# A change to a kernel

A Trainium2 kernel in raw Bass. Each change is traced through the code before it is run; then its result is given, and at the end why.

## The inputs

The reference program's inputs, by name, type and shape:

~~~text
x: float32 [6250, 256]
src: int32 [200000]
dst: int32 [200000]
L0_gnn_Wk: float32 [256, 256]
L0_gnn_bk: float32 [256]
L0_gnn_Wq: float32 [256, 256]
L0_gnn_bq: float32 [256]
L0_gnn_Wv: float32 [256, 256]
L0_gnn_bv: float32 [256]
L0_gnn_Wa: float32 [256, 256]
L0_gnn_ba: float32 [256]
L0_gnn_rel_att: float32 [8, 32, 32]
L0_gnn_rel_msg: float32 [8, 32, 32]
L0_gnn_rel_pri: float32 [8]
L0_gnn_skip: float32 []
L0_mix_kln_weight: float32 [8, 1, 32]
L0_mix_kln_bias: float32 [8, 1, 32]
L0_mix_vln_weight: float32 [8, 1, 32]
L0_mix_vln_bias: float32 [8, 1, 32]
L0_ffn_Wg: float32 [256, 8]
L0_ffn_bg: float32 [8]
L0_ffn_W1: float32 [8, 256, 1024]
L0_ffn_b1: float32 [8, 1024]
L0_ffn_W2: float32 [8, 1024, 256]
L0_ffn_b2: float32 [8, 256]
~~~

## The kernel

This version passes the check below. Parts that the changes do not touch are left out, as marked.

~~~python
from contextlib import ExitStack
import concourse.bass as bass
from concourse import mybir
F32 = mybir.dt.float32
I32 = mybir.dt.int32
U32 = mybir.dt.uint32
ALU = mybir.AluOpType
ACT = mybir.ActivationFunctionType
X = mybir.AxisListType.X
P = 128
N = 6250
E = 200000
D = 256
H = 8
DK = D // H
HALVES = D // P
NT = 50
RT = -(-N // P)
NP = NT * P
SLOTS = 8
GROUPS = 8
FAST = SLOTS * GROUPS
UNROLL = 3
BLOCKS = 13
EROWS = BLOCKS * P
SCHED = 512
SKIP = 65536.0
PASSES = -(-RT * GROUPS // UNROLL)
NEG = -1.0e30
LN_EPS = 1e-5
NE = 8
HID = 1024
HC = HID // P
TOK = 2 * P
PJ = 9
ATT = 30
SPL = 12
FFN = 12
def bcast(ap, dims):
    return ap.to_broadcast(dims)
def build(nc, a, out):
    kvd = nc.dram_tensor("kv_table", (NP, 2 * D), F32, kind="Internal").ap()
    xntd = nc.dram_tensor("xn_transposed", (NT, P, D), F32, kind="Internal").ap()
    aggd = nc.dram_tensor("aggregated", (NT, P, D), F32, kind="Internal").ap()
    rpd = nc.dram_tensor("row_pointers", ((NT + 1) * P, 1), I32, kind="Internal").ap()
    schedd = nc.dram_tensor("schedule", (SCHED, 2), I32, kind="Internal").ap()
    with ExitStack() as root:
        root.enter_context(nc.allow_non_contiguous_dma(reason="columns of a few thousand entries, once"))
        def sb(ctx, name, shape, dt=F32):
            return ctx.enter_context(nc.sbuf_tensor(name, shape, dt))
        def pb(ctx, name, shape, dt=F32):
            return ctx.enter_context(nc.psum_tensor(name, shape, dt))
        def sem(name):
            return root.enter_context(nc.semaphore(name))
        ident = sb(root, "ident", [P, P])
        ones = sb(root, "ones", [P, P])
        a_fold = sb(root, "a_fold", [P, HALVES, D])
        mix_w = sb(root, "mix_w", [P, HALVES, P])
        aba = sb(root, "aba", [P, D])
        small = sb(root, "small", [P, 16])
        alpha = small[:, 0:1]
        two_minus_alpha = small[:, 1:2]
        eps_ln = small[:, 2:3]
        zero_col = small[:, 3:4]
        valid = sb(root, "valid", [P, NT])
        att = ExitStack()
        qtab = sb(att, "qtab", [P, NT, D])
        start_f = sb(att, "start_f", [P, NT])
        deg_f = sb(att, "deg_f", [P, NT])
        counts = sb(att, "counts", [1, 4], I32)
        over_n = sb(att, "over_n", [1, 2 * NT], I32)
        sched = sb(att, "sched", [1, 2 * SCHED], I32)
        idx_tab = sb(att, "idx_tab", [P, NT * FAST], I32)
        neg_tab = sb(att, "neg_tab", [P, NT * FAST])
        pro = ExitStack()
        wq = sb(pro, "wq", [P, HALVES, D])
        wkv = sb(pro, "wkv", [P, HALVES, 2 * D])
        bias = sb(pro, "bias", [P, 3 * D])
        kln_wc = sb(pro, "kln_wc", [P, HALVES])
        kln_bc = sb(pro, "kln_bc", [P, HALVES])
        vln_wb = sb(pro, "vln_wb", [P, D])
        vln_bb = sb(pro, "vln_bb", [P, D])
        head_mask = sb(pro, "head_mask", [P, P])
        pre = ExitStack()
        w_raw = sb(pre, "w_raw", [P, 4, HALVES, D])
        b_col = sb(pre, "b_col", [P, 4, HALVES])
        rel = sb(pre, "rel", [P, 2, HALVES, P])
        pri = sb(pre, "pri", [P, HALVES])
        qdiag = sb(pre, "qdiag", [P, HALVES, P])
        adiag = sb(pre, "adiag", [P, P])
        first = sb(pre, "first", [P, BLOCKS], I32)
        first_f = sb(pre, "first_f", [P, BLOCKS])
        spread = sb(pre, "spread", [P, EROWS])
        firsts = sb(pre, "firsts", [P, EROWS])
        junk = sb(pre, "junk", [P, EROWS])
        node_i = sb(pre, "node_i", [P, NT], I32)
        node_f = sb(pre, "node_f", [P, NT])
        coarse = sb(pre, "coarse", [P, NT])
        block_f = sb(pre, "block_f", [P, NT])
        block_i = sb(pre, "block_i", [P, NT], I32)
        rows = sb(pre, "rows", [P, NT, P], I32)
        fine = sb(pre, "fine", [P, NT])
        start_i = sb(pre, "start_i", [P, NT + 1], I32)
        end_i = sb(pre, "end_i", [P, NT], I32)
        end_f = sb(pre, "end_f", [P, NT])
        slot_i = sb(pre, "slot_i", [P, FAST], I32)
        slot_f = sb(pre, "slot_f", [P, FAST])
        fpos_i = sb(pre, "fpos_i", [P, SCHED // P], I32)
        fpos = sb(pre, "fpos", [P, SCHED // P])
        window = sb(pre, "window", [P, NT, FAST], I32)
        upto = sb(pre, "upto", [NT, NT])
        tmax = sb(pre, "tmax", [NT, 1])
        tint = sb(pre, "tint", [NT, 2], I32)
        tng = sb(pre, "tng", [NT, 4])
        gend = sb(pre, "gend", [P, NT])
        grow = sb(pre, "grow", [P, NT])
        orow = sb(pre, "orow", [P, 2 * NT])
        sch_f = sb(pre, "sch_f", [P, SCHED // P, 4])
        sch_i = sb(pre, "sch_i", [P, SCHED // P, 2], I32)
        k3_i = sb(pre, "k3_i", [1, SCHED], I32)
        k3_f = sb(pre, "k3_f", [1, SCHED])
        cnt_f = sb(pre, "cnt_f", [1, 4])
        pre_ps = ExitStack()
        ps_first = pb(pre_ps, "ps_first", [P, 4, 512])
        ps_w = pb(pre_ps, "ps_w", [P, 3, 512])
        ps_small = pb(pre_ps, "ps_small", [P, 512])
        pre_ps.close()
        pre.close()
        prj = ExitStack()
        xt = sb(prj, "xt", [P, 2, D])
        st6 = sb(prj, "st6", [P, 2, 6])
        mv = sb(prj, "mv", [P, 2, 2])
        rstd = sb(prj, "rstd", [P, 2, 1])
        xn = sb(prj, "xn", [P, 2, D])
        hsum = sb(prj, "hsum", [P, 2, H])
        hss = sb(prj, "hss", [P, 2, H])
        hr = sb(prj, "hr", [P, 2, H])
        xc = sb(prj, "xc", [P, 2, D])
        sq = sb(prj, "sq", [P, 2, D])
        nh = sb(prj, "nh", [P, 2, D])
        xnt = sb(prj, "xnt", [P, 2, HALVES, P])
        kvst = sb(prj, "kvst", [P, 2, 2 * D])
        zeros = sb(prj, "zeros", [P, 512])
        s_col = sb(prj, "s_col", [P, HALVES])
        t_col = sb(prj, "t_col", [P, HALVES])
        mtmp = sb(prj, "mtmp", [P, 4, P])
        prj_ps = ExitStack()
        ps_t = pb(prj_ps, "ps_t", [P, 2, 512])
        ps_q = pb(prj_ps, "ps_q", [P, 2, 512])
        ps_kv = pb(prj_ps, "ps_kv", [P, 2, 512])
        ps_g = pb(prj_ps, "ps_g", [P, 512])
        prj_ps.close()
        prj.close()
        pro.close()
        acc = sb(att, "acc", [P, NT, D])
        m_tab = sb(att, "m_tab", [P, NT, H])
        z_tab = sb(att, "z_tab", [P, NT, H])
        kv = [sb(att, f"kv{k}", [P, SLOTS, 2 * D]) for k in range(UNROLL)]
        idx = [sb(att, f"idx{k}", [P, SLOTS], I32) for k in range(UNROLL)]
        prod = sb(att, "prod", [P, SLOTS * D])
        ex = [sb(att, f"ex{k}", [P, (SLOTS + 1) * H]) for k in range(UNROLL)]
        hmax = [sb(att, f"hmax{k}", [P, H]) for k in range(UNROLL)]
        mnew = [sb(att, f"mnew{k}", [P, H]) for k in range(UNROLL)]
        zsum = [sb(att, f"zsum{k}", [P, H]) for k in range(UNROLL)]
        o_pos = sb(att, "o_pos", [P, 2])
        o_posi = sb(att, "o_posi", [P, 1], I32)
        o_win = sb(att, "o_win", [P, SLOTS], I32)
        o_msk = sb(att, "o_msk", [P, 2, SLOTS])
        iota8 = sb(att, "iota8", [P, SLOTS])
        att_ps = ExitStack()
        ps_sum = [pb(att_ps, f"ps_sum{k}", [P, 512]) for k in range(UNROLL)]
        att_ps.close()
        att.close()
        w1 = sb(root, "w1", [P, NE, HALVES, HID])
        w2 = sb(root, "w2", [P, NE, HC, D])
        wg = sb(root, "wg", [P, HALVES, NE])
        b1 = sb(root, "b1", [P, NE * HC])
        b1r = sb(root, "b1r", [NE * HC, P])
        b2 = sb(root, "b2", [NE, D])
        bgb = sb(root, "bgb", [P, NE])
        iotae = sb(root, "iotae", [P, NE])
        fx = sb(root, "fx", [P, 2, D])
        fxnt = sb(root, "fxnt", [P, 2, HALVES, P])
        fagg = sb(root, "fagg", [P, 2, D])
        faggt = sb(root, "faggt", [P, 2, HALVES, P])
        x2 = sb(root, "x2", [P, 2, D])
        x3 = sb(root, "x3", [P, 2, D])
        x3t = sb(root, "x3t", [P, HALVES, TOK])
        fst = sb(root, "fst", [P, 2, 6])
        fmv = sb(root, "fmv", [P, 2, 2])
        frs = sb(root, "frs", [P, 2, 1])
        lg = sb(root, "lg", [P, 2, NE])
        top = sb(root, "top", [P, 2, 8])
        topi = sb(root, "topi", [P, 2, 8], U32)
        topf = sb(root, "topf", [P, 2, 8])
        gw = sb(root, "gw", [P, 2, 4])
        wd = sb(root, "wd", [P, 2, NE])
        wd2 = sb(root, "wd2", [P, 2, NE])
        wdt = sb(root, "wdt", [NE, 2, P])
        hid = sb(root, "hid", [P, 2, HC, TOK])
        ffn_ps = ExitStack()
        ps_h = pb(ffn_ps, "ps_h", [P, 4, 2, TOK])
        ps_y = pb(ffn_ps, "ps_y", [P, 2, 2, D])
        ps_a = pb(ffn_ps, "ps_a", [P, 2, D])
        ps_b = pb(ffn_ps, "ps_b", [P, 512])
        names = """pool_const w_in small_in first_in dve_pre dve_prj dve_att dve_pjl dve_attl dve_spt dve_spl dve_ffl ffn_step dve_step act_pre pe_pre
            block_ready rows_in start_ready start_out end_in window_in sched_ready sched_out sched_in prep_done
            tables_ready pool_step pool_ready
            xnt_ready kvst_ready st_free xnt_out kv_out x2_free x_in0 x_in1 x_free var_ready std_ready xn_ready xt_ps hss_ready hstd_ready
            nh_ready proj_ps gram_ps x_loaded prj_stored gram_done mix_ready
            o_idx o_winin o_kvidx o_gath o_sready o_pready o_vready o_sum att_done agg_out agg_ready left
            w_ffn w_ffns fx_in fagg_in fxn_in agt_ps agt_sb res_ps var2 std2 x3_ready x3_ps x3_sb gate_ps gate_d gate_e gate_n wd_ready wdt_ps wdt_sb
            b2_ps h_ps h_sb y_ps y_used out_ready outd in_free b1_ps ffn_const""".split()
        S = {n: sem(n) for n in names}
        idx_ready = [sem(f"idx_ready{k}") for k in range(UNROLL)]
        kv_free = [sem(f"kv_free{k}") for k in range(UNROLL)]
        gathered = [sem(f"gathered{k}") for k in range(UNROLL)]
        s_ready = [sem(f"s_ready{k}") for k in range(UNROLL)]
        p_ready = [sem(f"p_ready{k}") for k in range(UNROLL)]
        v_ready = [sem(f"v_ready{k}") for k in range(UNROLL)]
        summed = [sem(f"summed{k}") for k in range(UNROLL)]
        def chain(eng, s, i=0, per=0, first=0):
            n = [0]
            def link(ins, carry=False):
                n[0] += 1
                ins.then_inc(s, 1)
                eng.wait_ge(s, i * per + first + n[0])
                if carry:
                    eng.sem_inc(S["dve_step"], 1)
            link.n = n
            return link
# ... lines 232 to 234 left out
        def gather(pool, dst_ap, table, idx_ap, bound, s):
            pool.indirect_dma_start(out=dst_ap, out_offset=None, in_=table,
                                    in_offset=bass.IndirectOffsetOnAxis(ap=idx_ap, axis=0),
                                    bounds_check=bound, oob_is_err=False).then_inc(s, 16)
        def pool_wait(pool, s, value):
            pool.wait_ge(s, value)
            pool.sem_inc(S["pool_step"], 1)
# ... lines 242 to 289 left out
            def load(i):
                sp.dma_start(fagg[:, :, :], aggd[bass.ds(2 * i, 2)].rearrange("t p f -> p t f")).then_inc(S["fx_in"], 16)
                sp.dma_start(fxnt[:, :, :, :], xntd[bass.ds(2 * i, 2)].rearrange("t p (c f) -> p t c f", c=HALVES))\
                    .then_inc(S["fx_in"], 16)
                sp.dma_start(fx[:, :, :], a["x"][bass.ds(2 * i * P, TOK), :].rearrange("(t p) f -> p t f", p=P))\
                    .then_inc(S["fx_in"], 16)
            def store(i):
                sp.wait_ge(S["out_ready"], i + 1)
                sp.dma_start(out[bass.ds(2 * i * P, TOK), :].rearrange("(t p) f -> p t f", p=P), x2[:, :, :])\
                    .then_inc(S["outd"], 16)
                sp.wait_ge(S["outd"], 16 * i + 16)
                sp.sem_inc(S["x2_free"], 1)
# ... lines 302 to 309 left out
        def _(pool):
# ... lines 311 to 352 left out
            for s in range(SLOTS):
                g.memset(iota8[:, s:s + 1], float(s)).then_inc(S["pool_ready"], 1)
            pool.wait_ge(S["tables_ready"], 1)
            passes = pool.value_load(counts[0:1, 0:1], min_val=1, max_val=PASSES)
# ... lines 357 to 491 left out
                def up(e):
                    for q in range(HC // 2):
                        pe.wait_ge(S["h_sb"], 32 * i + 4 * e + q + 1)
                        for j in range(2):
                            c0 = (2 * q + j) * P
                            for c in range(HALVES):
                                ins = mm(ps_h[:, q, j, :], w1[:, e, c, c0:c0 + P], x3t[:, c, :],
                                         start=(c == 0), stop=(c == HALVES - 1), skip_group_check=True)
                        ins.then_inc(S["h_ps"], 1)
                def down(e):
                    pe.wait_ge(S["h_sb"], 32 * i + 4 * (e + 1) + 4)
                    pe.wait_ge(S["y_used"], 8 * i + e + 1)
                    for b in range(2):
                        for c in range(HC):
                            ins = mm(ps_y[:, e % 2, b, :], hid[:, e % 2, c, b * P:(b + 1) * P], w2[:, e, c, :],
                                     start=(c == 0), stop=(c == HC - 1))
                    ins.then_inc(S["y_ps"], 1)
# ... lines 509 to 579 left out
        def _(dve):
# ... lines 581 to 600 left out
            ts(adiag[:, :], ident[:, :], alpha, None, ALU.mult).then_inc(S["dve_pre"], 1)
            dve.wait_ge(S["pe_pre"], 3)
            v.tensor_copy(wq[:, :, :], ps_w[:, 0, :].rearrange("p (c n) -> p c n", c=HALVES))
            v.tensor_copy(wkv[:, :, 0:D], ps_w[:, 1, :].rearrange("p (c n) -> p c n", c=HALVES))
            v.tensor_copy(wkv[:, :, D:2 * D], ps_w[:, 2, :].rearrange("p (c n) -> p c n", c=HALVES))
            v.tensor_copy(a_fold[:, :, :], ps_small[:, :].rearrange("p (c n) -> p c n", c=HALVES)).then_inc(S["dve_pre"], 1)
            dve.wait_ge(S["pe_pre"], 4)
            link(v.tensor_copy(bias[:, :].rearrange("p (a n) -> p a n", a=3), ps_w[:, :, 0:D]))
            for c in range(4):
                w = min(512, EROWS - 512 * c)
                ins = v.tensor_copy(firsts[:, 512 * c:512 * c + w], ps_first[:, c, 0:w])
            link(ins)
            link(v.tensor_copy(node_f[:, :], node_i[:, :]))
            with dve.Fori(0, NT) as t:
                ts(junk[:, :], firsts[:, :], node_f[:, bass.ds(t, 1)], 0.0, ALU.is_lt, ALU.add,
                   accum_out=coarse[:, bass.ds(t, 1)]).then_inc(S["dve_att"], 1)
                dve.wait_ge(S["dve_att"], t + 1)
            link(ts(block_f[:, :], coarse[:, :], -1.0, 0.0, ALU.add, ALU.max))
            v.tensor_copy(block_i[:, :], block_f[:, :]).then_inc(S["block_ready"], 1)
            dve.wait_ge(S["rows_in"], 16 * NT)
            with dve.Fori(0, NT) as t:
                ts(junk[:, 0:P], rows[:, bass.ds(t, 1), :].rearrange("p a c -> p (a c)"), node_f[:, bass.ds(t, 1)], 0.0,
                   ALU.is_lt, ALU.add, accum_out=fine[:, bass.ds(t, 1)]).then_inc(S["dve_att"], 1)
                dve.wait_ge(S["dve_att"], NT + t + 1)
            link(stt(start_f[:, :], block_f[:, :], float(P), fine[:, :], ALU.mult, ALU.add))
            v.tensor_copy(start_i[:, 0:NT], start_f[:, :]).then_inc(S["start_ready"], 1)
            dve.wait_ge(S["end_in"], 16)
            link(v.tensor_copy(end_f[:, :], end_i[:, :]))
            link(tt(deg_f[:, :], end_f[:, :], start_f[:, :], ALU.subtract))
            ts(valid[:, :], deg_f[:, :], 0.5, None, ALU.is_gt).then_inc(S["dve_pre"], 1)
            dve.wait_ge(S["pe_pre"], 5)
            link(red(tmax[:, :], ps_small[0:NT, 0:P], X, ALU.max))
            link(ts(tint[:, 0:1], tmax[:, :], float(SLOTS - 1), None, ALU.add))
            link(ts(tint[:, 1:2], tint[:, 0:1], 3, None, ALU.logical_shift_right))
            link(v.tensor_copy(tng[:, 2:3], tint[:, 1:2]))
            link(ts(tng[:, 0:1], tng[:, 2:3], 1.0, float(GROUPS), ALU.max, ALU.min))
            link(ts(tng[:, 3:4], tng[:, 2:3], -float(GROUPS), 0.0, ALU.add, ALU.max))
            ts(tng[:, 1:2], tng[:, 3:4], 1.0, None, ALU.max).then_inc(S["dve_pre"], 1)
            dve.wait_ge(S["pe_pre"], 6)
            v.tensor_copy(gend[:, :], ps_small[:, 128:128 + NT])
            v.tensor_copy(grow[:, :], ps_small[:, 192:192 + NT])
            v.tensor_copy(orow[:, 0:NT], ps_small[:, 256:256 + NT])
            link(v.tensor_copy(orow[:, NT:2 * NT], ps_small[:, 320:320 + NT]))
            v.tensor_copy(over_n[:, 0:NT], orow[0:1, NT:2 * NT])
            link(tt(over_n[:, NT:2 * NT], orow[0:1, 0:NT], orow[0:1, NT:2 * NT], ALU.subtract))
            link(v.tensor_copy(fpos[:, :], fpos_i[:, :]))
            for c in range(SCHED // P):
                link(ts(junk[:, 0:RT], gend[:, 0:RT], fpos[:, c:c + 1], 0.0, ALU.is_le, ALU.add,
                        accum_out=sch_f[:, c, 0:1]))
                link(stt(junk[:, 0:RT], gend[:, 0:RT], fpos[:, c:c + 1], grow[:, 0:RT], ALU.is_le, ALU.mult,
                         accum_out=sch_f[:, c, 1:2]))
                link(tt(sch_f[:, c, 2:3], fpos[:, c:c + 1], sch_f[:, c, 1:2], ALU.subtract))
            link(ts(sch_f[:, :, 2], sch_f[:, :, 2], float(GROUPS - 1), None, ALU.min))
            link(stt(sch_f[:, :, 3], sch_f[:, :, 0], float(GROUPS), sch_f[:, :, 2], ALU.mult, ALU.add))
            v.tensor_copy(sch_i[:, :, 0], sch_f[:, :, 0])
            v.tensor_copy(sch_i[:, :, 1], sch_f[:, :, 3]).then_inc(S["sched_ready"], 1)
            link(v.tensor_copy(k3_f[:, :], k3_i[:, :]))
            link(ts(junk[0:1, 0:SCHED], k3_f[:, :], gend[0:1, RT - 1:RT], 0.0, ALU.is_lt, ALU.add, accum_out=cnt_f[:, 0:1]))
            link(ts(cnt_f[:, 1:2], ps_small[0:1, 384:385], 0.5, None, ALU.is_gt))
            link(v.tensor_copy(counts[:, 0:2], cnt_f[:, 0:2]))
            link(v.tensor_copy(slot_f[:, :], slot_i[:, :]))
            neg3 = neg_tab[:, :].rearrange("p (t s) -> p t s", t=NT)
            link(tt(neg3, bcast(slot_f[:, :].unsqueeze(1), [P, NT, FAST]), bcast(deg_f[:, :].unsqueeze(2), [P, NT, FAST]),
                    ALU.is_ge))
            dve.wait_ge(S["window_in"], 16 * NT)
            link(stt(idx_tab[:, :], neg_tab[:, :], SKIP, window[:, :, :].rearrange("p t s -> p (t s)"), ALU.mult, ALU.add))
            link(ts(neg_tab[:, :], neg_tab[:, :], NEG, None, ALU.mult))
            dve.wait_ge(S["sched_in"], 16)
            link(v.memset(zeros[:, :], 0.0))
            dve.sem_inc(S["x_free"], 1)
            dve.sem_inc(S["prep_done"], 1)
            pairs = range(2)
            with dve.Fori(0, NT // 2) as i:
                pl = chain(dve, S["dve_pjl"], i, PJ)
                for b in pairs:
                    dve.wait_ge(S[f"x_in{b}"], 16 * i + 16)
                    ins = v.bn_stats(st6[:, b, :], xt[:, b, :])
                pl(ins, carry=True)
                for b in pairs:
                    v.bn_aggr(mv[:, b, :], st6[:, b, :]).then_inc(S["var_ready"], 1)
                for b in pairs:
                    dve.wait_ge(S["std_ready"], 2 * i + b + 1)
                    pl(v.reciprocal(rstd[:, b, :], rstd[:, b, :]))
                    dve.wait_ge(S["var_ready"], 2 * i + b + 1)
                    ts(xn[:, b, :], xt[:, b, :], mv[:, b, 0:1], rstd[:, b, :], ALU.subtract, ALU.mult)\
                        .then_inc(S["xn_ready"], 1)
                dve.wait_ge(S["xn_ready"], 2 * i + 2)
                dve.sem_inc(S["x_free"], 1)
                xn4 = xn[:, :, :].rearrange("p b (h d) -> p b h d", h=H)
                for b in pairs:
                    ins = red(hsum[:, b, :], xn4[:, b], X, ALU.add)
                pl(ins)
                pl(ts(hsum[:, :, :], hsum[:, :, :], 1.0 / DK, None, ALU.mult))
                for b in pairs:
                    ins = tt(xc[:, b, :].rearrange("p (h d) -> p h d", h=H), xn4[:, b],
                             bcast(hsum[:, b, :].unsqueeze(2), [P, H, DK]), ALU.subtract)
                pl(ins)
                pl(tt(sq[:, :, :], xc[:, :, :], xc[:, :, :], ALU.mult))
                for b in pairs:
                    red(hss[:, b, :], sq[:, b, :].rearrange("p (h d) -> p h d", h=H), X, ALU.add)\
                        .then_inc(S["hss_ready"], 1)
                dve.wait_ge(S["hstd_ready"], 2 * i + 2)
                pl(ts(hss[:, :, :], hss[:, :, :], LN_EPS, None, ALU.add))
                pl(v.reciprocal(hr[:, :, :], hss[:, :, :]))
                dve.wait_ge(S["gram_ps"], 2 * i + 1)
                for b in pairs:
                    tt(nh[:, b, :].rearrange("p (h d) -> p h d", h=H), xc[:, b, :].rearrange("p (h d) -> p h d", h=H),
                       bcast(hr[:, b, :].unsqueeze(2), [P, H, DK]), ALU.mult).then_inc(S["nh_ready"], 1)
                for b in pairs:
                    dve.wait_ge(S["proj_ps"], 2 * i + b + 1)
                    tt(qtab[:, bass.ds(2 * i + b, 1), :].rearrange("p a f -> p (a f)"), ps_q[:, b, 0:D], bias[:, 0:D], ALU.add)
                    dve.wait_ge(S["st_free"], i + 1)
                    tt(kvst[:, b, :], ps_kv[:, b, :], bias[:, D:3 * D], ALU.add).then_inc(S["kvst_ready"], 1)
                assert pl.n[0] == PJ, pl.n[0]
            dve.wait_ge(S["gram_ps"], NT + 1)
            for c in range(HALVES):
                cs = slice(c * P, (c + 1) * P)
                sums = ps_g[:, D + c * P:D + (c + 1) * P]
                link(stt(mtmp[:, 0, :], sums, 1.0, ident[:, :], ALU.mult, ALU.mult, accum_out=s_col[:, c:c + 1]))
                link(tt(t_col[:, c:c + 1], kln_wc[:, c:c + 1], s_col[:, c:c + 1], ALU.mult))
                link(tt(mtmp[:, 0, :], ps_g[:, cs], vln_wb[:, cs], ALU.mult))
                link(ts(mtmp[:, 0, :], mtmp[:, 0, :], kln_wc[:, c:c + 1], None, ALU.mult))
                link(stt(mtmp[:, 1, :], vln_bb[:, cs], t_col[:, c:c + 1], mtmp[:, 0, :], ALU.mult, ALU.add))
                link(tt(mtmp[:, 2, :], sums, vln_wb[:, cs], ALU.mult))
                link(stt(mtmp[:, 3, :], vln_bb[:, cs], float(N), mtmp[:, 2, :], ALU.mult, ALU.add))
                link(stt(mtmp[:, 0, :], mtmp[:, 3, :], kln_bc[:, c:c + 1], mtmp[:, 1, :], ALU.mult, ALU.add))
                link(stt(mtmp[:, 1, :], mtmp[:, 0, :], 1.0 / N, head_mask[:, :], ALU.mult, ALU.mult))
                link(stt(mix_w[:, c, :], ident[:, :], two_minus_alpha, mtmp[:, 1, :], ALU.mult, ALU.add))
            dve.wait_ge(S["st_free"], NT // 2 + 1)
            dve.sem_inc(S["mix_ready"], 1)
            v.memset(m_tab[:, :, :], NEG)
            v.memset(z_tab[:, :, :], 0.0)
            v.memset(o_win[:, :], 0)
            link(v.memset(acc[:, :, :], 0.0))
            dve.sem_inc(S["tables_ready"], 1)
            def column(tab, t, w):
                return tab[:, bass.ds(t, 1), :].rearrange("p a f -> p (a f)")
            def stage(k, w, first):
                v.tensor_copy(idx[k][:, :], idx_tab[:, bass.ds(w * SLOTS, SLOTS)]).then_inc(idx_ready[k], 1)
            def scores(ln, k, t, neg, done):
                e3 = ex[k][:, 0:SLOTS * H].rearrange("p (s h) -> p s h", s=SLOTS)
                m = column(m_tab, t, H)
                ln(tt(prod[:, :].rearrange("p (s f) -> p s f", s=SLOTS), kv[k][:, :, 0:D],
                      bcast(qtab[:, bass.ds(t, 1), :], [P, SLOTS, D]), ALU.mult))
                ln(red(ex[k][:, 0:SLOTS * H], prod[:, :].rearrange("p (a d) -> p a d", d=DK), X, ALU.add))
                ln(tt(e3, e3, bcast(neg.unsqueeze(2), [P, SLOTS, H]), ALU.add))
                ln(red(hmax[k][:, :], e3.rearrange("p s h -> p h s"), X, ALU.max))
                ln(tt(mnew[k][:, :], hmax[k][:, :], m, ALU.max))
                tt(ex[k][:, SLOTS * H:], m, mnew[k][:, :], ALU.subtract)
                ln(tt(e3, e3, bcast(mnew[k][:, :].unsqueeze(1), [P, SLOTS, H]), ALU.subtract))
                ts(m, mnew[k][:, :], 1.0, None, ALU.mult).then_inc(done, 1)
            def weigh(ln, k, t, ready, value, done):
                e3 = ex[k][:, 0:SLOTS * H].rearrange("p (s h) -> p s h", s=SLOTS)
                z = column(z_tab, t, H)
                v4 = kv[k][:, :, D:2 * D].rearrange("p s (h d) -> p s h d", h=H)
                dve.wait_ge(ready, value)
                tt(v4, v4, bcast(e3.unsqueeze(3), [P, SLOTS, H, DK]), ALU.mult).then_inc(done, 1)
                red(zsum[k][:, :], e3.rearrange("p s h -> p h s"), X, ALU.add)
                ln(tt(z, z, ex[k][:, SLOTS * H:], ALU.mult))
                ln(tt(z, z, zsum[k][:, :], ALU.add))
            def add_up(ln, k, t, ready, value):
                o = column(acc, t, D)
                o3 = o.rearrange("p (h d) -> p h d", h=H)
                ln(tt(o3, o3, bcast(ex[k][:, SLOTS * H:].unsqueeze(2), [P, H, DK]), ALU.mult))
                dve.wait_ge(ready, value)
                ln(tt(o, o, ps_sum[k][:, 0:D], ALU.add))
            def entry(f):
                t = dve.value_load(sched[0:1, bass.ds(2 * f, 1)], min_val=0, max_val=NT - 1)
                w = dve.value_load(sched[0:1, bass.ds(2 * f + 1, 1)], min_val=0, max_val=NT * GROUPS - 1)
                return t, w
            passes = dve.value_load(counts[0:1, 0:1], min_val=1, max_val=PASSES)
            for k in range(UNROLL):
                w = dve.value_load(sched[0:1, 2 * k + 1:2 * k + 2], min_val=0, max_val=NT * GROUPS - 1)
                stage(k, w, True)
            with dve.Fori(0, passes) as i:
                ln = chain(dve, S["dve_attl"], i, ATT)
                ent = [entry(i * UNROLL + k) for k in range(UNROLL)]
                nxt = [entry(i * UNROLL + UNROLL + k)[1] for k in range(UNROLL)]
                def front(k):
                    t, w = ent[k]
                    dve.wait_ge(gathered[k], 16 * SLOTS * i + 16 * SLOTS)
                    scores(ln, k, t, neg_tab[:, bass.ds(w * SLOTS, SLOTS)], s_ready[k])
                    stage(k, nxt[k], False)
                    dve.wait_ge(s_ready[k], i + 1)
                def back(k):
                    weigh(ln, k, ent[k][0], p_ready[k], i + 1, v_ready[k])
                def total(k):
                    add_up(ln, k, ent[k][0], summed[k], i + 1)
                front(0)
                front(1)
                back(0)
                front(2)
                back(1)
                total(0)
                back(2)
                total(1)
                total(2)
                assert ln.n[0] == ATT, ln.n[0]
            flag = dve.value_load(counts[0:1, 1:2], min_val=0, max_val=1)
            with dve.If(flag > 0):
                with dve.Fori(0, NT) as t:
                    n = dve.value_load(over_n[0:1, bass.ds(t, 1)], min_val=1, max_val=E // SLOTS + 1)
                    n0 = dve.value_load(over_n[0:1, bass.ds(t + NT, 1)], min_val=0, max_val=E // SLOTS + NT)
                    lt = chain(dve, S["dve_spt"], t, 2)
                    lt(ts(o_pos[:, 0:1], start_f[:, bass.ds(t, 1)], float(FAST), None, ALU.add))
                    lt(ts(o_pos[:, 1:2], deg_f[:, bass.ds(t, 1)], -float(FAST), None, ALU.add), carry=True)
                    with dve.Fori(0, n) as i:
                        ln = chain(dve, S["dve_spl"], n0 + i, SPL)
                        v.tensor_copy(o_posi[:, :], o_pos[:, 0:1]).then_inc(S["o_idx"], 1)
                        ln(ts(o_msk[:, 0, :], iota8[:, :], o_pos[:, 1:2], None, ALU.is_ge))
                        ts(o_msk[:, 1, :], o_msk[:, 0, :], NEG, None, ALU.mult)
                        dve.wait_ge(S["o_winin"], 16 * (n0 + i) + 16)
                        stt(idx[0][:, :], o_msk[:, 0, :], SKIP, o_win[:, :], ALU.mult, ALU.add).then_inc(S["o_kvidx"], 1)
                        ts(o_pos[:, 0:1], o_pos[:, 0:1], float(SLOTS), None, ALU.add)
                        ln(ts(o_pos[:, 1:2], o_pos[:, 1:2], -float(SLOTS), None, ALU.add))
                        dve.wait_ge(S["o_gath"], 16 * SLOTS * (n0 + i) + 16 * SLOTS)
                        scores(ln, 0, t, o_msk[:, 1, :], S["o_sready"])
                        weigh(ln, 0, t, S["o_pready"], n0 + i + 1, S["o_vready"])
                        add_up(ln, 0, t, S["o_sum"], n0 + i + 1)
                        assert ln.n[0] == SPL, ln.n[0]
            link(ts(z_tab[:, :, :], z_tab[:, :, :], 0.5, None, ALU.max))
            link(v.reciprocal(z_tab[:, :, :], z_tab[:, :, :]))
            link(tt(z_tab[:, :, :], z_tab[:, :, :], bcast(valid[:, :].unsqueeze(2), [P, NT, H]), ALU.mult))
            acc4 = acc[:, :, :].rearrange("p t (h d) -> p (t h) d", h=H)
            link(tt(acc4, acc4, bcast(z_tab[:, :, :].rearrange("p t h -> p (t h)").unsqueeze(2), [P, NT * H, DK]), ALU.mult))
            dve.sem_inc(S["att_done"], 1)
            dve.wait_ge(S["agg_ready"], 1)
            dve.wait_ge(S["ffn_const"], 2)
            dve.wait_ge(S["w_ffns"], 64)
            link(v.tensor_copy(iotae[:, :], topi[:, 0, :]))
            dve.sem_inc(S["y_used"], 2)
            dve.sem_inc(S["ffn_step"], 1)
            with dve.Fori(0, NT // 2) as i:
                ln = chain(dve, S["dve_ffl"], i, FFN)
                dve.wait_ge(S["res_ps"], i + 1)
                dve.wait_ge(S["fx_in"], 48 * i + 48)
                dve.wait_ge(S["x2_free"], i + 1)
                ln(tt(x2[:, :, :], ps_a[:, :, :], fx[:, :, :], ALU.add))
                dve.sem_inc(S["in_free"], 1)
                ln(tt(x2[:, :, :], x2[:, :, :], bcast(aba[:, :].unsqueeze(1), [P, 2, D]), ALU.add))
                for b in pairs:
                    ins = v.bn_stats(fst[:, b, :], x2[:, b, :])
                ln(ins, carry=True)
                v.bn_aggr(fmv[:, 0, :], fst[:, 0, :])
                v.bn_aggr(fmv[:, 1, :], fst[:, 1, :]).then_inc(S["var2"], 1)
                dve.wait_ge(S["std2"], i + 1)
                ln(v.reciprocal(frs[:, :, :], frs[:, :, :]))
                for b in pairs:
                    ins = ts(x3[:, b, :], x2[:, b, :], fmv[:, b, 0:1], frs[:, b, :], ALU.subtract, ALU.mult)
                ins.then_inc(S["x3_ready"], 1)
                dve.wait_ge(S["gate_ps"], i + 1)
                ln(tt(lg[:, :, :], ps_b[:, 64:64 + 2 * NE].rearrange("p (b e) -> p b e", b=2),
                      bcast(bgb[:, :].unsqueeze(1), [P, 2, NE]), ALU.add), carry=True)
                for b in pairs:
                    ins = v.max(top[:, b, :], lg[:, b, :])
                ln(ins, carry=True)
                for b in pairs:
                    v.max_index(topi[:, b, :], top[:, b, :], lg[:, b, :])
                tt(gw[:, :, 0:1], top[:, :, 1:2], top[:, :, 0:1], ALU.subtract).then_inc(S["gate_d"], 1)
                dve.wait_ge(S["gate_d"], i + 1)
                ln(v.tensor_copy(topf[:, :, :], topi[:, :, :]))
                dve.wait_ge(S["gate_e"], i + 1)
                ln(ts(gw[:, :, 2:3], gw[:, :, 1:2], 1.0, None, ALU.add))
                ln(v.reciprocal(gw[:, :, 3:4], gw[:, :, 2:3]))
                ln(tt(gw[:, :, 2:3], gw[:, :, 1:2], gw[:, :, 3:4], ALU.mult))
                for b in pairs:
                    ts(wd[:, b, :], iotae[:, :], topf[:, b, 0:1], gw[:, b, 3:4], ALU.is_equal, ALU.mult)
                    ins = ts(wd2[:, b, :], iotae[:, :], topf[:, b, 1:2], gw[:, b, 2:3], ALU.is_equal, ALU.mult)
                ln(ins)
                tt(wd[:, :, :], wd[:, :, :], wd2[:, :, :], ALU.add).then_inc(S["wd_ready"], 1)
                dve.wait_ge(S["wd_ready"], i + 1)
                for e in range(NE):
                    dve.wait_ge(S["y_ps"], 8 * i + e + 1)
                    for b in pairs:
                        ins = stt(x2[:, b, :], ps_y[:, e % 2, b, :], wd[:, b, e:e + 1], x2[:, b, :], ALU.mult, ALU.add)
                    ins.then_inc(S["y_used"], 1)
                    dve.wait_ge(S["y_used"], 8 * i + e + 3)
                dve.wait_ge(S["b2_ps"], i + 1)
                ln(tt(x2[:, :, :], x2[:, :, :], ps_a[:, :, :], ALU.add))
                dve.sem_inc(S["out_ready"], 1)
                dve.sem_inc(S["ffn_step"], 1)
                assert ln.n[0] == FFN, ln.n[0]
def kernel(**inputs):
    import numpy as np
    import concourse.bacc as bacc
    from concourse.bass_utils import run_bass_kernel_spmd as run
    nc = bacc.Bacc("TRN2", target_bir_lowering=False, num_devices=1)
    arrays = {k: np.ascontiguousarray(v) for k, v in inputs.items()}
    arrays["x"] = np.concatenate([arrays["x"], np.zeros((NP - N, D), arrays["x"].dtype)])
    arrays["src"] = np.concatenate([arrays["src"], np.zeros(FAST, arrays["src"].dtype)]).reshape(-1, 1)
    arrays["dst"] = np.concatenate([arrays["dst"], np.full(EROWS * P - E, 1 << 20, arrays["dst"].dtype)]).reshape(EROWS, P)
    for k in arrays:
        if "ln_" in k:
            arrays[k] = arrays[k].reshape(-1)
    arrays["L0_gnn_skip"] = arrays["L0_gnn_skip"].reshape(1)
    dram = {k: nc.dram_tensor(k, v.shape, mybir.dt.from_np(v.dtype), kind="ExternalInput").ap() for k, v in arrays.items()}
    out = nc.dram_tensor("out", (NP, D), F32, kind="ExternalOutput").ap()
    build(nc, dram, out)
    r = run(nc, [arrays], core_ids=[0])
    return r.results[0]["out"][:N]
~~~

## The check

Each version is built for the chip and then run in the instruction-level simulator with its race detector on. The run must end, and the outputs must be finite and agree with the reference within bounds. A version can fail by a data race, a semaphore race, a deadlock, NaN or inf, wrong values, a read of memory that it has not written, or a refusal by the build. The simulator fills memory that was never written with NaN and refuses most reads of bytes that still belong to an earlier tile.

## Change 1, to the kernel above

~~~diff
--- before.py
+++ after.py
@@ -18,7 +18,7 @@
 RT = -(-N // P)
 NP = NT * P
 SLOTS = 8
-GROUPS = 8
+GROUPS = 2
 FAST = SLOTS * GROUPS
 UNROLL = 3
 BLOCKS = 13
@@ -798,6 +798,7 @@
                 assert ln.n[0] == ATT, ln.n[0]
             flag = dve.value_load(counts[0:1, 1:2], min_val=0, max_val=1)
             with dve.If(flag > 0):
+                dve.wait_ge(S["pool_ready"], SLOTS)
                 with dve.Fori(0, NT) as t:
                     n = dve.value_load(over_n[0:1, bass.ds(t, 1)], min_val=1, max_val=E // SLOTS + 1)
                     n0 = dve.value_load(over_n[0:1, bass.ds(t + NT, 1)], min_val=0, max_val=E // SLOTS + NT)
~~~

### Trace

1. The diff has two hunks.
 - `GROUPS = 8` becomes 2. FAST goes from 64 to 16 and PASSES from 131 to 33. `idx_tab`, `neg_tab`, `window`, `slot_i`, `slot_f`, the `src` padding, the `value_load` limits and the split between the fast loop and the overflow loop all follow.
 - `dve.wait_ge(S["pool_ready"], SLOTS)` is added inside DVE's overflow `If`, before reads of `iota8`.

2. Does the schedule still fit? RT = 49, so the fast list has at most 98 entries. Passes count `k3_f < gend[RT-1]`; if `k3_i` holds multiples of 3 (its fill is left out), that is 33, equal to PASSES. The last trip, i = 32, reads entries 96..98 and prefetches 99..101, within SCHED = 512. Beyond the end the tile count is 49 and the group is clipped by `float(GROUPS - 1)` to 1, so w = 49*2+1 = 99 = NT*GROUPS-1. The offset 99*8 = 792 plus 8 is 800 = NT*FAST. It closes exactly.

3. Is 8 groups written anywhere as a literal? The shift by 3 in `tint` divides by SLOTS, which is unchanged. `tng[:, 0:1]` is clipped to float(GROUPS) and `tng[:, 3:4]` subtracts float(GROUPS). `sch_f[:, :, 3]` multiplies by float(GROUPS). All printed uses follow the name.

4. Will overflow run? Mean degree is 200000/6250 = 32, above FAST = 16, so the flag must be 1. With a tile maximum of 48, ng = 6, two groups go to the fast loop and n = 4 to overflow. `n0` is the running total minus n, so tiles with 4 each give n0 = 0, 4, 8, provided `upto` sums inclusively; its fill is left out. An empty tile has n = 1 through the maximum with 1, matching min_val=1.

5. Do chain counts hold in the overflow? The inner body links two itself (`o_msk`, `o_pos`), `scores` six, `weigh` two and `add_up` two: 12 = SPL. The first trip waits to 12, trip 4 begins from 48, and the last continues by n0 + i. `dve_spt` has two links per tile. Fast: 3*(6+2+2) = 30 = ATT.

6. Who writes `iota8`? Pool does, in eight memsets, each `.then_inc(S["pool_ready"], 1)`. DVE reads it in `o_msk[:, 0, :]`. The Trainium skill's architecture page says engines are ordered only through semaphores, and the new wait for 8 orders all eight if no earlier increment exists. Lines 311 to 352 are left out, so an earlier increment cannot be excluded. Pool reaches those memsets before waiting for `tables_ready`, so the wait cannot block DVE in a cycle: DVE increments `tables_ready` before the fast loop.

7. Does DVE read its own results too early? `o_pos[:, 0:1]` is updated unlinked, but the following `o_pos[:, 1:2]` update is linked and waited; the Trainium skill's PSUM page calls VectorE's queue strict FIFO. `o_msk[:, 1, :]` precedes that link as well and is used later in `scores`. `m` is written with `o_sready`, and DVE then waits for `o_pready`. It closes if ACT's hidden step waits for `o_sready`.

8. Are shared buffers reused early? `idx[0]` is rewritten only after `o_gath` of the previous trip. `kv[0]` is regathered after `o_kvidx`, which follows the wait for `o_sum`. `o_win` was memset before `tables_ready`, and each trip waits for 16*(n0+i)+16. The other engines' overflow code is left out.

9. Are skipped slots safe? A masked slot has index at least 65536, above NP = 6400, so its row keeps old contents. After a fast pass these are finite if `kv` was initialised, which is left out. Its score gets -1e30 and its weight becomes 0 once a real maximum exists. A node with no edges is cleared by `valid`. Nodes past their list can read beyond E near the end of the edges, but their slots are masked; the window's bound is left out.

10. Does the changed layout matter? Each of `idx_tab` and `neg_tab` drops from 12800 to 3200 bytes, moving `acc` down by 19200, from about 87 KB to 68 KB. `w1` ends near 71 KB and now overlaps the start of `acc`. Could its load overtake the store to `aggd`? `w2` already overlapped `acc`, so some load already needed that order, but the loads' waits are left out; this stays open. `pro` and `acc` keep the same relative base, and `zeros` overlaps parts of `pre` before `slot_i`, so no new relation arises there.

11. Nothing printed fails. The riskiest new access is DVE's read of `iota8`, closed by the added wait against the eight increments. Remaining risks are the unseen overflow code on other engines and the `w1` load, either of which would be a race. The forecast is a pass.

Verdict before the run: it passes the check (chance of passing: 69 in 100).

### Result

The version passed the check.

## Why change 1 passed

A near version failed with a data race:

~~~text
RaceCondition: Single-core race (core 0)
READ(iota8) without proper synchronization with prior op WRITE(iota8) which is Pool instruction #223, but this READ is only synchronized with Pool instructions through #222.
Prior Instruction I-584 :  PL Memset out=[dt.float32@iota8_set:[[8, 128], [1, 1]]] mode=Const constant=0  update:S[pool_ready]++1
[cut]
~~~

From that version to this one:

~~~diff
--- before.py
+++ after.py
@@ -799,4 +799,5 @@
             flag = dve.value_load(counts[0:1, 1:2], min_val=0, max_val=1)
             with dve.If(flag > 0):
+                dve.wait_ge(S["pool_ready"], SLOTS)
                 with dve.Fori(0, NT) as t:
                     n = dve.value_load(over_n[0:1, bass.ds(t, 1)], min_val=1, max_val=E // SLOTS + 1)
~~~

The riskiest place is DVE's first read of `iota8` in the overflow loop, `ts(o_msk[:, 0, :], iota8[:, :], ...)`. Pool fills `iota8` with eight memsets, each with `.then_inc(S["pool_ready"], 1)`. The added `dve.wait_ge(S["pool_ready"], SLOTS)` asks for all 8 increments before the tile loop begins. Pool issues them before its own `pool.wait_ge(S["tables_ready"], 1)`, so the wait closes no cycle.

The near version differs by this line alone. Its message names the pair: the READ of `iota8` against Pool instruction #223, a Memset with constant 0 that updates `pool_ready`, with DVE ordered only through #222. That memset is the first of the eight. DVE's other waits therefore reached Pool's work only up to just before the fill.

The rule that decides it, from the skill's architecture page and the message, is that engines are ordered only through semaphores. In the kernel before the change the same read stands without the wait. Its protection is likely that the branch is not taken, since FAST = 64 is twice the mean degree of 32; the flag's value there is not printed. With FAST = 16 some node must exceed it, and the read runs.

The trace in hindsight. Step 6 decided it: eight increments, a wait for 8, and no cycle.

Step 2, likely false for one entry: "so w = 49*2+1 = 99". If `grow` holds each tile's group count, entry 98 has offset 98-98 = 0 and w = 98; 99 is right from entry 99 on, and the bound holds.

Steps 2, 4, 7, 8, 9 and 10 lean on left-out fills, bounds or other engines' code, as marked. Recounted from the first tensor, `acc` starts near 68000 bytes and `w1` ends near 70900, so step 10's overlap is real. The pass settles in the simulator that load, the unseen overflow code, and step 6's doubt about an earlier increment; for the chip these are not run.

To carry over. When a constant change makes a rarely taken branch run, list each buffer the branch reads that another engine wrote, and find a wait that covers that write before the read.
